# A change to a kernel

A Trainium2 kernel in Tile. Each change is traced through the code before it is run; then its result is given, and at the end why.

## The inputs

From the reference program:

~~~python
kernel_name = 'mk_recurrent_d1_jaxref_r4_d0d26a'
~~~

The reference program's inputs, by name, type and shape:

~~~text
L0_attn_x: float32 [16, 512, 256]
L0_attn_v_w: float32 [256, 256]
L0_attn_v_b: float32 [256]
L0_attn_out_w: float32 [256, 256]
L0_attn_out_b: float32 [256]
L0_attn_qmod_w: float32 [256, 16]
L0_attn_qmod_b: float32 [16]
L0_attn_kmod_w: float32 [256, 16]
L0_attn_kmod_b: float32 [16]
L0_attn_gate_w: float32 [256, 256]
L0_attn_gate_b: float32 [256]
L0_attn_mod_w: float32 [256, 128]
L0_attn_mod_b: float32 [128]
L0_attn_mod_basis: float32 [8, 16, 16]
L0_attn_freqs: float32 [16, 16, 8, 2]
L0_attn_amps: float32 [16, 16, 8]
L0_attn_phases: float32 [16, 16, 8]
L0_attn_cq_w: float32 [256, 128]
L0_attn_ck_w: float32 [256, 128]
L0_attn_ffn_w1: float32 [256, 1024]
L0_attn_ffn_b1: float32 [1024]
L0_attn_ffn_w2: float32 [1024, 256]
L0_attn_ffn_b2: float32 [256]
L0_attn_ln1_g: float32 [256]
L0_attn_ln1_b: float32 [256]
L0_attn_ln2_g: float32 [256]
L0_attn_ln2_b: float32 [256]
L0_ffn_w_gate: float32 [704, 256]
L0_ffn_w_up: float32 [704, 256]
L0_ffn_w_down: float32 [256, 704]
~~~

## The kernel

This version passes the check below.

~~~python
import math
from contextlib import ExitStack
import numpy as np
import concourse.bass as bass
import concourse.tile as tile
from concourse import mybir
from concourse.masks import make_identity
from concourse._compat import with_exitstack
F32 = mybir.dt.float32
I32 = mybir.dt.int32
F32R = mybir.dt.float32r
AF = mybir.ActivationFunctionType
ALU = mybir.AluOpType
AX = mybir.AxisListType
PSUM = bass.MemoryType.PSUM
DRAM = bass.MemoryType.DRAM
B, S, D = 16, 512, 256
H, M, W, R = 16, 16, 8, 8
HD = D // H
I_FF = 704
D_FF = 4 * D
ALPHA, MIX, STEP_A = 3.0, 0.15, 6.0
P = 128
NT = S // P
NC = D // P
CR = 8
SLOT = 32
VS = HD + 1
KS = 4 * CR + 4
KM = KS + 2
RV = 640
NEG = -1.0e30
LN_EPS = 1e-5
ROUND = 12582912.0
TURN = 6.283185
LEVEL = 6291456.0
EXPONENT = 0x7F800000
UNDER = 1.0 + 2.0**-22
@with_exitstack
def tile_block(ctx: ExitStack, tc: tile.TileContext, a: dict, pos: bass.AP, win: bass.AP, out: bass.AP):
    nc = tc.nc
    in_order = mybir.DependencyInfo(mybir.DependencyClass.NoSync, mybir.DependencyReason.DATA)
    class InOrder:
        def __init__(self, engine, fixed):
            self.engine, self.fixed, self.last = engine, fixed, None
        def follow(self, i):
            if self.fixed:
                if self.last is not None:
                    tc.add_manual_dep(i.ins, self.last.name, in_order, reason="order of an engine")
                self.last = i.ins
            return i
        def __getattr__(self, name):
            op = getattr(self.engine, name)
            return lambda *args, **kw: self.follow(op(*args, **kw))
    pe, dve = InOrder(nc.tensor, True), InOrder(nc.vector, False)
    def row_to_partitions(pool, src, n, name, eng=None):
        t = pool.tile([P, n], F32, name=name, tag=name)
        (eng or nc.sync).dma_start(out=t, in_=src.partition_broadcast(P))
        return t
    keep = ctx.enter_context(tc.tile_pool(name="keep", bufs=1))
    dram = ctx.enter_context(tc.tile_pool(name="scratch", bufs=1, space=DRAM))
    rstd = [keep.tile([P, NT], F32, name=f"rs{b}", tag=f"rs{b}") for b in range(B)]
    nmr = [keep.tile([P, NT], F32, name=f"nmr{b}", tag=f"nmr{b}") for b in range(B)]
    ident = keep.tile([P, P], F32, name="ident", tag="ident")
    make_identity(nc, ident)
    mhalf = keep.tile([P, NT], F32, name="mhalf", tag="mhalf")
    nc.gpsimd.memset(mhalf, -0.5)
    rv = dram.tile([B, H, RV], F32, name="rv", tag="rv")
    sb = ctx.enter_context(tc.tile_pool(name="sb", bufs=1))
    ps_m = ctx.enter_context(tc.tile_pool(name="ps_m", bufs=1, space=PSUM))
    ps_s = ctx.enter_context(tc.tile_pool(name="ps_s", bufs=1, space=PSUM))
    ps_c = ctx.enter_context(tc.tile_pool(name="ps_c", bufs=1, space=PSUM))
    ps = ctx.enter_context(tc.tile_pool(name="ps", bufs=3, space=PSUM))
    def load_x(b):
        t = sb.tile([P, NT, D + 2], F32, name=f"x_{b}", tag="x", bufs=2)
        nc.sync.dma_start(out=t[:, :, :D], in_=a["x"][b].rearrange("(t p) d -> p t d", p=P))
        return t
    def statistics(mv, src):
        st = sb.tile([P, nc.vector.BN_STATS_DIM], F32, name="st", tag="st", bufs=2)
        dve.bn_stats(st, src)
        dve.bn_aggr(mv, st)
    def inverse_deviation(rs, var):
        nc.gpsimd.tensor_scalar(rs, var, LN_EPS, None, ALU.add)
        nc.gpsimd.tensor_tensor(rs, rs, mhalf[:, : rs.shape[1]], ALU.pow)
    def statistics_of(b, x):
        for t in range(NT):
            statistics(x[:, t, D : D + 2], x[:, t, :D])
        inverse_deviation(rstd[b], x[:, :, D + 1])
        nc.gpsimd.tensor_scalar(nmr[b], x[:, :, D], -1.0, None, ALU.mult)
        nc.gpsimd.tensor_tensor(nmr[b], nmr[b], rstd[b], ALU.mult)
    def layernorm(src, mean, rs, gain, bias):
        dve.scalar_tensor_tensor(src, src, mean, gain, ALU.subtract, ALU.mult)
        dve.scalar_tensor_tensor(src, src, rs, bias, ALU.mult, ALU.add)
    x_first = load_x(0)
    FR = 2 * 32 + H
    pos_sb = sb.tile([FR, S], F32, name="pos_sb", tag="ct0")
    fr = sb.tile([FR, M * W], F32, name="fr", tag="xqT")
    fr2 = sb.tile([H, M * W, 2], F32, name="fr2", tag="sl", bufs=2)
    dve.memset(pos_sb, 0.0)
    dve.memset(fr, 0.0)
    nc.sync.dma_start(out=fr2, in_=a["freqs"].rearrange("h m w c -> h (m w) c"))
    nc.sync.dma_start(out=fr[64:FR, :], in_=a["phases"].rearrange("h m w -> h (m w)"))
    for c in range(3):
        nc.sync.dma_start(out=pos_sb[32 * c : 32 * c + H, :], in_=pos[c].partition_broadcast(H))
    wq = keep.tile([P, NC, P], F32, name="wq", tag="wq")
    wk = keep.tile([P, NC, P], F32, name="wk", tag="wk")
    wm = keep.tile([P, NC, 64], F32, name="wm", tag="wm")
    m_bias = keep.tile([64, 1], F32, name="m_bias", tag="m_bias")
    wv = keep.tile([P, NC, D], F32, name="wv", tag="wv")
    wo = keep.tile([P, NC, D], F32, name="wo", tag="wo")
    nc.gpsimd.memset(wm, 0.0)
    nc.gpsimd.memset(m_bias, 0.0)
    for w, name in ((wq, "cq_w"), (wk, "ck_w")):
        nc.scalar.dma_start(out=w, in_=a[name].rearrange("(c p) n -> p c n", p=P))
    for at, name in ((0, "qmod"), (32, "kmod")):
        nc.scalar.dma_start(out=wm[:, :, at : at + H], in_=a[name + "_w"].rearrange("(c p) n -> p c n", p=P))
        nc.scalar.dma_start(out=m_bias[at : at + H, :], in_=a[name + "_b"].rearrange("(h o) -> h o", o=1))
    nc.scalar.dma_start(out=wv, in_=a["v_w"].rearrange("(c p) n -> p c n", p=P))
    NF = D_FF // P
    w1 = keep.tile([P, NC, D_FF], F32, name="w1", tag="w1")
    w2 = keep.tile([P, NF, D], F32, name="w2", tag="w2")
    fb1 = keep.tile([P, NF], F32, name="fb1", tag="fb1")
    sums = keep.tile([P, P], F32R, name="sums", tag="sums")
    rows = keep.tile([P, 3, D], F32R, name="rows", tag="rows")
    NI = (I_FF + P - 1) // P
    i_rows = [min(P, I_FF - i * P) for i in range(NI)]
    wgT = keep.tile([P, NC, I_FF], F32, name="wgT", tag="wgT")
    wuT = keep.tile([P, NC, I_FF], F32, name="wuT", tag="wuT")
    wdT = keep.tile([P, NI, D], F32, name="wdT", tag="wdT")
    v_aug = [keep.tile([P, NT, H, VS], F32, name=f"va{i}", tag=f"va{i}") for i in range(2)]
    def fp4_stages(dst, src, n, width):
        nb = width // 16
        widest = D if width <= D else I_FF
        def temporary(name, columns):
            return sb.tile([P, widest // columns], F32, name=f"{name}{widest}", tag=f"{name}{widest}")[
                :n, : width // columns
            ]
        amax, scale, inv = (temporary(x, 16) for x in ("amax", "scale", "inv"))
        m = temporary("m", 1)
        def blocks(t):
            return t.rearrange("p (n k) -> p n k", k=16)
        def per_block(t):
            return t.unsqueeze(2).to_broadcast([n, nb, 16])
        dve.tensor_reduce(amax, blocks(src), AX.X, ALU.max, apply_absolute_value=True)
        dve.tensor_scalar(inv, amax, UNDER / 6.0, UNDER * 1e-12, ALU.mult, ALU.max)
        dve.reciprocal(inv, inv)
        nc.gpsimd.tensor_tensor(blocks(dst), blocks(src), per_block(inv), ALU.mult)
        nc.gpsimd.tensor_scalar(scale, amax, 1.0 / 6.0, 1e-12, ALU.mult, ALU.max)
        yield
        dve.tensor_scalar(m.bitcast(I32), dst.bitcast(I32), EXPONENT, None, ALU.bitwise_and)
        dve.tensor_scalar(m, m, 1.0, LEVEL, ALU.max, ALU.mult)
        yield
        dve.tensor_tensor(dst, dst, m, ALU.add)
        yield
        dve.tensor_tensor(dst, dst, m, ALU.subtract)
        nc.gpsimd.tensor_tensor(blocks(dst), blocks(dst), per_block(scale), ALU.mult)
    def fp4(dst, src, n, width):
        for _ in fp4_stages(dst, src, n, width):
            pass
    def bank(name):
        return ps.tile([P, 512], F32, name=name, tag="mm")
    mm = pe.matmul
    def turn(dst, src, one=ident):
        pe.transpose(dst, src, one)
    mask = sb.tile([P, S], F32, name="mask", tag="mask")
    nc.gpsimd.memset(mask, 0.0)
    nc.gpsimd.affine_select(
        out=mask[:, S - P :], in_=mask[:, S - P :], pattern=[[-1, P]], compare_op=ALU.is_ge, fill=NEG,
        base=P - 1, channel_multiplier=-1,
    )
    q_d = [dram.tile([H, KS, S], F32, name=f"q_d{i}", tag=f"q_d{i}") for i in range(2)]
    k_d = [dram.tile([H, KM, S], F32, name=f"k_d{i}", tag=f"k_d{i}") for i in range(2)]
    units = sb.tile([2 * H, S], F32, name="units", tag="junk")
    dve.memset(units, 1.0)
    own = 4 * CR
    for i in range(2):
        for image, at in ((q_d[i], own + 2), (k_d[i], own), (k_d[i], own + 4)):
            nc.sync.dma_start(out=image[:, at : at + 2, :], in_=units)
    cp = ps_c.tile([P, S], F32, name="cp", tag="cp")
    dve.memset(cp, 0.0)
    xns, vas, gates = {}, {}, {}
    later = []
    def caught_up():
        while later:
            later.pop(0)()
    SHARED = (((0, 0),), ((1, 0), (3, 384)), ((2, 0),))
    def biased(acc, i, lhs, rhs):
        mm(acc, sums, rows[:, i, :], start=True, stop=False)
        for c in range(len(lhs)):
            mm(acc, lhs[c], rhs[c], start=False, stop=(c == len(lhs) - 1))
    def project(b, x):
        xn = sb.tile([P, NT, D], F32, name=f"xn_{b}", tag="xn", bufs=3)
        xns[b] = xn
        for t in range(NT):
            nc.scalar.activation(
                xn[:, t, :], x[:, t, :D], AF.Identity, bias=nmr[b][:, t : t + 1], scale=rstd[b][:, t : t + 1]
            )
        xnT = sb.tile([P, NC, S], F32, name=f"xnT_{b}", tag="xnT")
        for c in range(NC):
            tp = bank(f"xtp_{b}_{c}")
            for t in range(NT):
                turn(tp[:, t * P : (t + 1) * P], xn[:, t, c * P : (c + 1) * P])
            if b == 0:
                nc.scalar.activation(xnT[:, c, :], tp, AF.Copy, accum_out=pooled_first[:, c : c + 1])
            else:
                nc.scalar.copy(xnT[:, c, :], tp)
            yield 0.43
        def halves(name, tag):
            return tuple(
                sb.tile([P, S], F32R, name=f"{name}_{half}_{b}", tag=t, bufs=n)
                for half, t, n in (("hi", "hi", 2), ("lo", tag, 1))
            )
        def split(acc, hi, lo, flip, scale, bias, places):
            step = slice(None, None, -1) if flip else slice(None)
            if bias is None:
                nc.scalar.activation(hi[:, step], acc, AF.Copy, scale=scale)
                op, by = ALU.mult, scale
            else:
                nc.scalar.activation(hi[:, step], acc, AF.Identity, bias=bias)
                op, by = ALU.add, bias
            def rest():
                dve.scalar_tensor_tensor(lo[:, step], acc, by, hi[:, step].bitcast(F32), op, ALU.subtract)
                for half, to in zip((hi, lo), places):
                    for place in to:
                        nc.sync.dma_start(out=place, in_=half.bitcast(F32))
            later.append(rest)
        def projected(w, n):
            acc = bank(f"qk_{b}_{w.name}")
            for c in range(NC):
                mm(acc[:n], w[:, c, :], xnT[:, c, :], start=(c == 0), stop=(c == NC - 1))
            return acc
        qi, ki = q_d[b % 2], k_d[b % 2]
        def content(image, *which):
            return [image[:, CR * i : CR * (i + 1), :] for i in which]
        acc = projected(wq, P)
        split(acc, *halves("q", "hT" if b > 1 else "lo"), True, MIX / math.sqrt(8.0), None, (content(qi, 0, 1), content(qi, 2, 3)))
        yield 1.71
        acc = projected(wk, P)
        split(acc, *halves("k", "lo"), False, 1.0, None, (content(ki, 0, 2), content(ki, 1, 3)))
        yield 1.71
        acc = projected(wm, 64)
        hi, lo = halves("m", "lo")
        for p0, image, at, flip in ((0, qi, own, True), (32, ki, own + 2, False)):
            part = slice(p0, p0 + H)
            split(acc[part], hi[part], lo[part], flip, 1.0, m_bias[part, :], [[image[:, at + i, :]] for i in range(2)])
        yield 1.71
        va = v_aug[b % 2]
        vas[b] = va
        for t in range(NT):
            vp = bank(f"vp_{b}_{t}")
            biased(
                vp[:, :D], 0, [xnT[:, c, t * P : (t + 1) * P] for c in range(NC)], [wv[:, c, :] for c in range(NC)]
            )
            nc.scalar.copy(va[:, t, :, 0:HD], vp[:, :D].rearrange("p (h d) -> p h d", d=HD))
            yield 0.96
    def operands(b, g):
        qs, ks = [], []
        for pair in range(2):
            qT = sb.tile([P, S], F32R, name=f"qT_{b}_{g}_{pair}", tag="qT", bufs=4)
            kT = sb.tile([P, S], F32R, name=f"kT_{b}_{g}_{pair}", tag="kT", bufs=4)
            for i in range(2):
                h = 4 * g + 2 * pair + i
                nc.sync.dma_start(out=qT[64 * i : 64 * i + KS, :].bitcast(F32), in_=q_d[b % 2][h])
                nc.sync.dma_start(out=kT[64 * i : 64 * i + KM, :].bitcast(F32), in_=k_d[b % 2][h])
            qs.append(qT)
            ks.append(kT)
        mx = sb.tile([P, 4, NT], F32, name=f"mx_{b}_{g}", tag="mx", bufs=2)
        return qs, ks, mx
    def maxima(b, g, ops, step, pair):
        qs, ks, mx = ops
        acc = ps_m.tile([P, 2, S], F32, name=f"ms_{b}_{g}_{pair}_{step}", tag="ms")
        for t, at in SHARED[step]:
            n = S - t * P
            for i in range(2):
                p0 = 64 * i
                mm(
                    acc[:, i, at : at + n],
                    qs[pair][p0 : p0 + KS, t * P : (t + 1) * P],
                    ks[pair][p0 : p0 + KS, :n],
                    start=True,
                    stop=True,
                    skip_group_check=True,
                )
        for t, at in SHARED[step]:
            n = S - t * P
            for i in range(2):
                junk = sb.tile([P, S], F32, name=f"junk_{b}_{g}_{pair}_{i}_{t}", tag="junk")
                dve.tensor_tensor_reduce(
                    junk[:, :n], acc[:, i, at : at + n], mask[:, S - n :], 1.0, -3.0e38, ALU.add, ALU.max,
                    mx[:, 2 * pair + i, t : t + 1],
                )
    def subtracted(b, g, ops):
        qs, ks, mx = ops
        n = 4 * NT
        mp = bank(f"mp_{b}_{g}")
        turn(mp[:n, :P], mx.rearrange("p h t -> p (h t)"))
        hi = sb.tile([n, P], F32R, name=f"mhi_{b}_{g}", tag="mhi")
        lo = sb.tile([n, P], F32R, name=f"mlo_{b}_{g}", tag="mlo")
        nc.scalar.activation(hi, mp[:n, :P], AF.Copy, scale=-1.0)
        dve.scalar_tensor_tensor(lo, mp[:n, :P], -1.0, hi.bitcast(F32), ALU.mult, ALU.subtract)
        for pair in range(2):
            for i, half in enumerate((hi, lo)):
                nc.sync.dma_start(
                    out=qs[pair][KS + i :: 64, :].bitcast(F32).rearrange("h (t p) -> h t p", p=P),
                    in_=half[2 * pair * NT : 2 * (pair + 1) * NT, :].bitcast(F32),
                )
    def table_of(b, g):
        table = sb.tile([P, 4, S], F32, name=f"table_{b}_{g}", tag="table", bufs=2)
        line = rv[b, 4 * g, :]
        nc.sync.dma_start(out=table, in_=bass.AP(line.tensor, line.offset, [[1, P], [RV, 4], [1, S]]))
        return table
    def weights(b, g, ops, table, where, step, pair):
        qs, ks, mx = ops
        width = sum(S - j * P for j, at in SHARED[step])
        if pair == 0:
            pr = sb.tile([P, 4, width], F32, name=f"pr_{b}_{g}_{step}", tag=f"pr{step}", bufs=2 if step == 0 else 1)
            for j, at in SHARED[step]:
                where[j] = pr[:, :, at : at + S - j * P]
            where[NT + step] = pr
        pr = where[NT + step]
        acc = ps_s.tile([P, 2, S], F32, name=f"ws_{b}_{g}_{pair}_{step}", tag="ws")
        for j, at in SHARED[step]:
            n = S - j * P
            for i in range(2):
                p0 = 64 * i
                mm(
                    acc[:, i, at : at + n],
                    ks[pair][p0 : p0 + KM, j * P : (j + 1) * P],
                    qs[pair][p0 : p0 + KM, :n],
                    start=True,
                    stop=True,
                    skip_group_check=True,
                )
        nc.scalar.activation(pr[:, 2 * pair : 2 * pair + 2, :], acc[:, :, :width], AF.Exp)
        mine = slice(2 * pair, 2 * pair + 2)
        for j, at in SHARED[step]:
            part = where[j][:, mine, :]
            nc.gpsimd.tensor_tensor(part, part, table[:, mine, j * P :], ALU.mult)
    def context(b, g, where):
        for j in range(NT):
            n = S - j * P
            for i in range(4):
                mm(
                    cp[SLOT * i : SLOT * i + VS, :n],
                    vas[b][:, j, 4 * g + i, :],
                    where[j][:, i, :],
                    start=(j == 0),
                    stop=(j == NT - 1),
                    skip_group_check=True,
                )
        ct = sb.tile([P, S], F32, name=f"ct_{b}_{g}", tag=f"ct{g}")
        nc.scalar.copy(ct[:, ::-1], cp)
        return ct
    def output(b, h, cts, half, mv):
        cTs = {}
        def normal(t):
            tp = bank(f"ctp_{b}_{t}").rearrange("p (h s) -> p h s", s=SLOT)
            for g in range(H // 4):
                turn(tp[:, 4 * g : 4 * g + 4, :].rearrange("p h s -> p (h s)"), cts[g][:, t * P : (t + 1) * P])
            rinv = sb.tile([P, H], F32, name=f"rinv_{b}_{t}", tag="rinv", bufs=2)
            dve.reciprocal(rinv, tp[:, :, HD])
            cx = sb.tile([P, H, HD], F32, name=f"cx_{b}_{t}", tag="cx", bufs=3)
            dve.tensor_tensor(cx, tp[:, :, 0:HD], rinv.unsqueeze(2).to_broadcast([P, H, HD]), ALU.mult)
            return cx.rearrange("p h d -> p (h d)")
        def turned(t, cx):
            t2 = bank(f"ct2_{b}_{t}")
            for c in range(NC):
                turn(t2[:, c * P : (c + 1) * P], cx[:, c * P : (c + 1) * P])
            cTs[t] = sb.tile([P, D], F32, name=f"cT_{b}_{t}", tag="cx", bufs=3)
            nc.scalar.copy(cTs[t], t2[:, :D])
        def product(t):
            op = bank(f"op_{b}_{t}")
            cT = cTs[t]
            biased(op[:, :D], 1, [cT[:, c * P : (c + 1) * P] for c in range(NC)], [wo[:, c, :] for c in range(NC)])
            later.append(lambda: add(t, op))
        def add(t, op):
            dve.tensor_tensor(h[:, t, :], op[:, :D], h[:, t, :], ALU.add)
            statistics(mv[:, t, :], h[:, t, :])
        first, second = 2 * half, 2 * half + 1
        cx = normal(first)
        yield 0.43
        cx2 = normal(second)
        yield 0.43
        turned(first, cx)
        yield 0.21
        turned(second, cx2)
        yield 0.21
        product(first)
        yield 0.96
        product(second)
        yield 0.96
    def normalised(b, h, half, mv):
        rs = sb.tile([P, 2], F32, name=f"rs1_{b}_{half}", tag="rs1")
        inverse_deviation(rs, mv[:, 2 * half : 2 * half + 2, 1])
        for i in range(2):
            t = 2 * half + i
            layernorm(h[:, t, :], mv[:, t, 0:1], rs[:, i : i + 1], g1, b1)
    def turned_h(b, h, half):
        hT = sb.tile([P, NC, 2 * P], F32, name=f"hT_{b}_{half}", tag="hT")
        tp = bank(f"htp_{b}_{half}")
        for c in range(NC):
            for t in range(2):
                turn(tp[:, (2 * c + t) * P : (2 * c + t + 1) * P], h[:, 2 * half + t, c * P : (c + 1) * P])
        nc.scalar.copy(hT.rearrange("p c t -> p (c t)"), tp)
        return hT
    def expand(b, half, hT):
        acts = []
        for f in range(NF):
            fp = bank(f"f1_{b}_{half}_{f}")
            for c in range(NC):
                mm(fp[:, : 2 * P], w1[:, c, f * P : (f + 1) * P], hT[:, c, :], start=(c == 0), stop=(c == NC - 1))
            act = sb.tile([P, 2 * P], F32, name=f"act_{b}_{half}_{f}", tag="act", bufs=NF + 2)
            nc.scalar.activation(act, fp[:, : 2 * P], AF.Gelu, bias=fb1[:, f : f + 1])
            acts.append(act)
        return acts
    def contract(b, h, half, acts, mv):
        def add(t, f2):
            dve.tensor_tensor(h[:, t, :], f2[:, :D], h[:, t, :], ALU.add)
            statistics(mv[:, t, :], h[:, t, :])
        for t in range(2 * half, 2 * half + 2):
            f2 = bank(f"f2_{b}_{t}")
            at = (t % 2) * P
            mm(f2[:, :D], sums, rows[:, 2, :], start=True, stop=False)
            for f in range(NF):
                mm(f2[:, :D], acts[f][:, at : at + P], w2[:, f, :], start=False, stop=(f == NF - 1))
                if f % 2:
                    yield 0.88
            later.append(lambda t=t, f2=f2: add(t, f2))
    def finish(b, h, half, mv, gated):
        rs = sb.tile([P, 2], F32, name=f"rs2_{b}_{half}", tag="rs2")
        inverse_deviation(rs, mv[:, 2 * half : 2 * half + 2, 1])
        for i in range(2):
            t = 2 * half + i
            layernorm(h[:, t, :], mv[:, t, 0:1], rs[:, i : i + 1], g2, b2)
            xr = sb.tile([P, D], F32, name=f"xr_{b}_{t}", tag="xr", bufs=2)
            nc.sync.dma_start(out=xr, in_=a["x"][b, t * P : (t + 1) * P, :])
            gt = gated[:, t, :]
            nc.gpsimd.tensor_tensor(gt, gt, h[:, t, :], ALU.mult)
            nc.gpsimd.tensor_tensor(gt, gt, xr, ALU.add)
            nc.sync.dma_start(out=out[b, t * P : (t + 1) * P, :], in_=gt)
    HI = I_FF // 2
    def quantised(b, t):
        xq = sb.tile([P, D], F32, name=f"xq_{b}_{t}", tag="xq", bufs=2)
        return xq, fp4_stages(xq, xns[b][:, t, :], P, D)
    def turned_x(b, t, xq):
        tp = bank(f"xqtp_{b}_{t}")
        for c in range(NC):
            turn(tp[:, c * P : (c + 1) * P], xq[:, c * P : (c + 1) * P])
        xqT = sb.tile([P, D], F32, name=f"xqT_{b}_{t}", tag="xqT")
        nc.scalar.copy(xqT, tp[:, :D])
        return xqT
    def hidden(b, t, xqT):
        hid = sb.tile([P, I_FF], F32, name=f"hid_{b}_{t}", tag="hid", bufs=2)
        for s in range(2):
            cut = slice(s * HI, (s + 1) * HI)
            if s == 0:
                both = ps_s.tile([P, 2, S], F32, name=f"gu_{b}_{t}", tag="ws")
                gp, up = both[:, 0, :], both[:, 1, :]
            else:
                gp, up = bank(f"gp_{b}_{t}"), bank(f"up_{b}_{t}")
            for wT, acc in ((wgT, gp), (wuT, up)):
                for c in range(NC):
                    mm(
                        acc[:, :HI],
                        xqT[:, c * P : (c + 1) * P],
                        wT[:, c, cut],
                        start=(c == 0),
                        stop=(c == NC - 1),
                    )
            sl = sb.tile([P, HI], F32, name=f"sl_{b}_{t}_{s}", tag="sl", bufs=2)
            nc.scalar.activation(sl, gp[:, :HI], AF.Silu)
            dve.tensor_tensor(hid[:, cut], up[:, :HI], sl, ALU.mult)
        return hid, fp4_stages(hid, hid, P, I_FF)
    def turned_hidden(b, t, hq):
        hqT = sb.tile([P, NI, P], F32, name=f"hqT_{b}_{t}", tag="hqT")
        for first, count in ((0, 4), (4, 2)):
            tp = bank(f"hqtp_{b}_{t}_{first}")
            for i in range(count):
                n = i_rows[first + i]
                turn(tp[:n, i * P : (i + 1) * P], hq[:, (first + i) * P : (first + i) * P + n])
            full = sum(i_rows[first + i] == P for i in range(count))
            nc.scalar.copy(hqT[:, first : first + full, :].rearrange("p i t -> p (i t)"), tp[:, : full * P])
            if full < count:
                n = i_rows[first + full]
                nc.scalar.copy(hqT[:n, first + full, :], tp[:n, full * P : (full + 1) * P])
        return hqT
    def gate(b, t, hqT):
        dp = bank(f"dp_{b}_{t}")
        for i in range(NI):
            n = i_rows[i]
            mm(dp[:, :D], hqT[:n, i, :], wdT[:n, i, :], start=(i == 0), stop=(i == NI - 1))
        nc.scalar.activation(gates[b][:, t, :], dp[:, :D], AF.Silu)
    class Work:
        def __init__(self, pieces):
            self.pieces, self.left = pieces, 0.0
        def spend(self, budget):
            self.left += budget
            while self.left > 0.0:
                cost = next(self.pieces, None)
                if cost is None:
                    break
                self.left -= cost
    def take(pieces, count):
        for _ in range(count):
            yield next(pieces)
    amps_rows = sb.tile([H, M * W], F32, name="amps_rows", tag="mhi")
    nc.scalar.dma_start(out=amps_rows, in_=a["amps"].rearrange("h m w -> h (m w)"))
    def early(n, name):
        return sb.tile([P, D], F32, name=name, tag="act", bufs=NF + 2)[:n]
    gw = [early(P, f"gw{c}") for c in range(NC)]
    mw = early(P, "mw").rearrange("p (c n) -> p c n", c=NC)
    gb = early(B, "gb")
    mb = sb.tile([P, 1], F32, name="mb", tag="mb")
    basis = sb.tile([P, M], F32, name="basis", tag="basis")
    window = sb.tile([P, S], F32, name="window", tag="hT")
    zeros = sb.tile([P, 2, RV - S], F32, name="zeros", tag="mlo")
    for c in range(NC):
        nc.scalar.dma_start(out=gw[c], in_=a["gate_w"][c * P : (c + 1) * P, :])
    nc.scalar.dma_start(out=mw, in_=a["mod_w"].rearrange("(c p) n -> p c n", p=P))
    plain = sb.tile([1, 3, D], F32, name="plain", tag="pr1")
    low = sb.tile([1, 3, D], F32R, name="low", tag="hqT")
    for i, name in enumerate(("v_b", "out_b", "ffn_b2")):
        nc.scalar.dma_start(out=plain[:, i, :], in_=a[name].rearrange("(o n) -> o n", o=1))
    dve.memset(rows.bitcast(F32), 0.0)
    dve.memset(sums.bitcast(F32), 1.0)
    statistics_of(0, x_first)
    nc.scalar.copy(rows[0:1], plain)
    dve.tensor_tensor(low, plain, rows[0:1].bitcast(F32), ALU.subtract)
    nc.sync.dma_start(out=rows[1:2].bitcast(F32), in_=low.bitcast(F32))
    for t in v_aug:
        nc.gpsimd.memset(t, 1.0)
    pooled_first = sb.tile([P, NC], F32, name="pooled_first", tag="pooled_first")
    x_second = load_x(1)
    def raw_weights(name, parts):
        t = sb.tile([P, I_FF], F32, name=name, tag="hid", bufs=2)
        for to, cut, src in parts:
            nc.sync.dma_start(out=t[to, cut], in_=src)
        return t
    every = slice(0, P)
    def gate_and_up_weights():
        last, half = 5 * P, I_FF - 5 * P
        both = ((a["w_gate"], wgT), (a["w_up"], wuT))
        turning = None
        for i in range(6):
            if i < 4:
                (src, wT), first = both[i % 2], i // 2 * 2
                parts = [(every, slice(k * D, (k + 1) * D), src[(first + k) * P : (first + k + 1) * P, :]) for k in range(2)]
                places = [(wT[:, :, first * P : (first + 2) * P], 0, 2 * P)]
            elif i == 4:
                parts = [(every, slice(k * D, (k + 1) * D), both[k][0][last - P : last, :]) for k in range(2)]
                places = [(both[k][1][:, :, last - P : last], k * P, P) for k in range(2)]
            else:
                parts = [(slice(k * half, (k + 1) * half), slice(0, D), both[k][0][last:, :]) for k in range(2)]
                places = [(both[k][1][:, :, last:], k * half, half) for k in range(2)]
            width = D if i == 5 else 2 * D
            raw = raw_weights(f"raw_{i}", parts)
            fp4(raw[:, :width], raw[:, :width], P, width)
            if turning is not None:
                turn_weights(*turning)
            turning = (i, raw, width, places)
            yield 0.43
        turn_weights(*turning)
        yield 0.2
    def turn_weights(i, raw, width, places):
        tp = bank(f"wtp_{i}")
        rows_ = width // NC
        for k in range(width // D):
            for c in range(NC):
                turn(tp[:, c * rows_ + k * P : c * rows_ + (k + 1) * P], raw[:, k * D + c * P : k * D + (c + 1) * P])
        for to, at, n in places:
            nc.scalar.copy(to, tp[:, :width].rearrange("p (c n) -> p c n", c=NC)[:, :, at : at + n])
    gate_and_up = gate_and_up_weights()
    next(gate_and_up)
    beginning = project(0, x_first)
    for _ in take(beginning, 5):
        caught_up()
    ops = operands(0, 0)
    def banded(name, free, pattern, base, width):
        t = sb.tile([P] + free, F32, name=name, tag=name)
        nc.gpsimd.memset(t, 1.0)
        nc.gpsimd.affine_select(
            out=t, in_=t, pattern=pattern, compare_op=ALU.is_ge, fill=0.0, base=base, channel_multiplier=1
        )
        nc.gpsimd.affine_select(
            out=t, in_=t, pattern=[[-k, n] for k, n in pattern], compare_op=ALU.is_ge, fill=0.0,
            base=width - 1 - base, channel_multiplier=-1,
        )
        return t
    of_head = banded("of_head", [H // 2], [[-M, H // 2]], 0, M)
    of_mod = banded("of_mod", [H], [[-R, H]], 0, R)
    of_gate = banded("of_gate", [2, 2 * M], [[M * W, 2], [-W, 2 * M]], 0, W)
    nc.gpsimd.dma_start(out=gb, in_=a["gate_b"].partition_broadcast(B))
    nc.gpsimd.dma_start(out=mb, in_=a["mod_b"].rearrange("(p o) -> p o", o=1))
    for r in range(R):
        nc.gpsimd.dma_start(out=basis[r::R, :], in_=a["mod_basis"][r])
    nc.gpsimd.dma_start(out=window, in_=win.partition_broadcast(P))
    nc.gpsimd.memset(zeros, 0.0)
    nc.gpsimd.dma_start(
        out=rv.rearrange("b h u -> (b h) u").rearrange("(p n) u -> p n u", n=2)[:, :, S:RV], in_=zeros
    )
    own_rows = sb.tile([FR, H], F32, name="own_rows", tag="mdT")
    dve.memset(own_rows, 0.0)
    for c in range(3):
        at = slice(32 * c, 32 * c + H)
        nc.scalar.copy(own_rows[at, :], ident[at, at])
        if c < 2:
            nc.scalar.copy(fr[at, :], fr2[:, :, c])
    nc.scalar.activation(pos_sb, pos_sb, AF.Copy, scale=1.0 / (2.0 * math.pi))
    frs = sb.tile([FR, H, M * W], F32, name="frs", tag="pr0", bufs=2)
    dve.tensor_tensor(
        frs, fr.unsqueeze(1).to_broadcast([FR, H, M * W]), own_rows.unsqueeze(2).to_broadcast([FR, H, M * W]), ALU.mult
    )
    ap = bank("amps_ps")
    turn(ap[:, :H], amps_rows, ident[:H, :H])
    amp = sb.tile([P, H, 2 * M], F32, name="amp", tag="junk")
    dve.tensor_tensor(
        amp.rearrange("p (k e) q -> p k e q", e=2),
        ap[:, :H].rearrange("p (k e) -> p k e", e=2).unsqueeze(3).to_broadcast([P, H // 2, 2, 2 * M]),
        of_gate.unsqueeze(1).to_broadcast([P, H // 2, 2, 2 * M]),
        ALU.mult,
    )
    mod = early(P, "mod").rearrange("p (h m) -> p h m", m=M)
    dve.tensor_tensor(
        mod, basis.unsqueeze(1).to_broadcast([P, H, M]), of_mod.unsqueeze(2).to_broadcast([P, H, M]), ALU.mult
    )
    def gate_tables(first, n, pT):
        md = bank(f"md_{first}")
        for c in range(NC):
            mm(md[:, :n], mw[:, c, :], pT[:, c, :], start=(c == 0), stop=(c == NC - 1))
        yield 0.5
        mdT = sb.tile([P, B], F32, name=f"mdT_{first}", tag="mdT")
        dve.tensor_scalar(mdT[:, :n], md[:, :n], mb, None, ALU.add)
        gp = bank(f"gl_{first}")
        for c in range(NC):
            mm(gp[:n, : H * M], pT[:, c, :], gw[c], start=(c == 0), stop=False)
        mm(gp[:n, : H * M], mdT[:, :n], mod.rearrange("p h m -> p (h m)"), start=False, stop=True)
        flat = early(n, f"gl_{first}")
        gl = flat.rearrange("b (h m) -> b h m", m=M)
        dve.tensor_tensor(flat, gp[:n, : H * M], gb[:n], ALU.add)
        mx = sb.tile([B, H], F32, name=f"gmx_{first}", tag="gmx")[:n]
        dve.tensor_reduce(mx, gl, AX.X, ALU.max)
        dve.tensor_tensor(gl, gl, mx.unsqueeze(2).to_broadcast([n, H, M]), ALU.subtract)
        nc.scalar.activation(gl, gl, AF.Exp)
        sm = sb.tile([B, H], F32, name=f"gsm_{first}", tag="gsm")[:n]
        dve.tensor_reduce(sm, gl, AX.X, ALU.add)
        dve.reciprocal(sm, sm)
        dve.tensor_tensor(gl, gl, sm.unsqueeze(2).to_broadcast([n, H, M]), ALU.mult)
        yield 0.6
        gT = bank(f"gT_{first}")
        for c in range(2):
            turn(gT[:, c * B : c * B + n], flat[:, c * P : (c + 1) * P], ident[:n, :n])
        yield 0.2
        own = early(P, f"own_{first}").rearrange("p (c n) -> p c n", c=2)
        dens = sb.tile([P, 2, S], F32, name=f"dens_{first}", tag="table", bufs=2)
        rows_ = H // 2 * n
        for c in range(2):
            mine = own[:, c, :rows_]
            dve.tensor_tensor(
                mine.rearrange("p (h b) -> p h b", b=n),
                gT[:, c * B : c * B + n].unsqueeze(1).to_broadcast([P, H // 2, n]),
                of_head.unsqueeze(2).to_broadcast([P, H // 2, n]),
                ALU.mult,
            )
            kn = bank(f"kern_{first}_{c}")
            mm(kn[:rows_], mine, kernels[:, c, :], start=True, stop=True)
            nc.scalar.activation(dens[:rows_, c, :], kn[:rows_], AF.Sigmoid, scale=STEP_A)
            dve.scalar_tensor_tensor(
                dens[:rows_, c, :], dens[:rows_, c, :], ALPHA, window[:rows_], ALU.mult, ALU.mult
            )
        nc.scalar.activation(dens[:rows_], dens[:rows_], AF.Exp)
        for c in range(2):
            nc.sync.dma_start(
                out=rv[first : first + n, c * H // 2 : (c + 1) * H // 2, 0:S].rearrange("b h u -> h b u"),
                in_=dens[:rows_, c, :],
            )
    pT_first = sb.tile([P, NC, 1], F32, name="pT_first", tag="pT_first")
    dve.tensor_scalar(pT_first[:, :, 0], pooled_first, 1.0 / S, None, ALU.mult)
    kernels = sb.tile([P, 2, S], F32, name="kernels", tag="gated", bufs=2)
    tables = gate_tables(0, 1, pT_first)
    next(gate_and_up)
    kps = [bank(f"kernels_ps{c}") for c in range(2)]
    rests = {}
    for k in range(H // 2 + 1):
        if k < H // 2:
            pool, tag = ((ps_m, "ms"), (ps_s, "ws"))[k % 2]
            arg = pool.tile([P, 2, S], F32, name=f"arg{k}", tag=tag)
            for e in range(2):
                mm(arg[:, e, :], frs[:, 2 * k + e, :], pos_sb, start=True, stop=True)
            rests[k] = sb.tile([P, 2, S], F32, name=f"rest{k}", tag="table", bufs=2)
            dve.tensor_scalar(rests[k], arg, ROUND, None, ALU.add)
            dve.scalar_tensor_tensor(rests[k], rests[k], -ROUND, arg, ALU.add, ALU.subtract)
        if k in (1, 3, 5):
            next(tables)
        if k in (2, 4, 6, 8):
            next(gate_and_up)
        if k > 0:
            k -= 1
            tag, bufs = (("pr1", 1), ("gated", 2))[k % 2]
            sines = sb.tile([P, 2, S], F32, name=f"sines{k}", tag=tag, bufs=bufs)
            nc.scalar.activation(sines, rests[k], AF.Sin, scale=-TURN)
            acc, row = kps[k // 4], 2 * M * (k % 4)
            for e in range(2):
                mm(
                    acc[row : row + 2 * M, :], amp[:, 2 * k + e, :], sines[:, e, :],
                    start=(e == 0), stop=(e == 1), skip_group_check=True,
                )
            if k % 4 == 3:
                nc.scalar.copy(kernels[:, k // 4, :], acc)
    for _ in tables:
        pass
    for i in range(6):
        maxima(0, 0, ops, i // 2, i % 2)
        next(beginning, None)
    subtracted(0, 0, ops)
    xq, stages = quantised(0, 0)
    for _ in stages:
        pass
    def down_weights():
        for c in range(NC):
            raw = raw_weights(f"raw_d{c}", [(every, slice(0, I_FF), a["w_down"][c * P : (c + 1) * P, :])])
            for _ in fp4_stages(raw, raw, P, I_FF):
                yield 0.3
            yield 0.3
            for first, count in ((0, 4), (4, 2)):
                tp = bank(f"wtp_d{c}_{first}")
                for i in range(count):
                    n = i_rows[first + i]
                    turn(tp[:n, i * P : (i + 1) * P], raw[:, (first + i) * P : (first + i) * P + n])
                full = sum(i_rows[first + i] == P for i in range(count))
                cols = slice(c * P, (c + 1) * P)
                nc.scalar.copy(
                    wdT[:, first : first + full, cols], tp[:, : full * P].rearrange("p (i n) -> p i n", n=P)
                )
                if full < count:
                    n = i_rows[first + full]
                    nc.scalar.copy(wdT[:n, first + full, cols], tp[:n, full * P : (full + 1) * P])
            yield 1.3
    nc.scalar.dma_start(out=fb1, in_=a["ffn_b1"].rearrange("(c p) -> p c", p=P))
    for w, name in ((w1, "ffn_w1"), (w2, "ffn_w2")):
        nc.sync.dma_start(out=w, in_=a[name].rearrange("(c p) n -> p c n", p=P))
    g1 = row_to_partitions(keep, a["ln1_g"], D, "g1")
    b1 = row_to_partitions(keep, a["ln1_b"], D, "b1")
    g2 = row_to_partitions(keep, a["ln2_g"], D, "g2")
    b2 = row_to_partitions(keep, a["ln2_b"], D, "b2")
    nc.sync.dma_start(out=wo, in_=a["out_w"].rearrange("(c p) n -> p c n", p=P))
    pooled = early(B - 1, "pooled")
    seconds, spread = {}, {}
    def read(b):
        statistics_of(b, seconds[b])
        spread[b] = sb.tile([P, NT, B - 1], F32, name=f"spread_{b}", tag="spread", bufs=6)
        nc.gpsimd.memset(spread[b], 0.0)
        nc.gpsimd.tensor_copy(spread[b][:, :, b - 1], rstd[b])
    def pool_of(b):
        acc = bank(f"pooled_{b}")[: B - 1]
        for t in range(NT):
            mm(acc[:, : D + 1], spread[b][:, t, :], seconds[b][:, t, : D + 1], start=(t == 0), stop=(t == NT - 1))
        shift = sb.tile([B, 1], F32, name=f"shift_{b}", tag="shift")[: B - 1]
        nc.scalar.copy(shift, acc[:, D : D + 1])
        if b == 1:
            dve.tensor_scalar(pooled, acc[:, :D], shift, None, ALU.subtract)
        else:
            dve.scalar_tensor_tensor(pooled, acc[:, :D], shift, pooled, ALU.subtract, ALU.add)
    def means(first, last):
        for b in range(first, last + 1):
            if b + 1 < B:
                read(b + 1)
            pool_of(b)
            if b + 2 < B:
                seconds[b + 2] = load_x(b + 2)
            yield 1.8
    def gates_of_rest():
        tp = bank("pooled_tp")
        for c in range(NC):
            turn(tp[:, c * B : c * B + B - 1], pooled[:, c * P : (c + 1) * P], ident[: B - 1, : B - 1])
        pT = sb.tile([P, NC, B - 1], F32, name="pT", tag="pT")
        nc.scalar.activation(
            pT, tp[:, : NC * B].rearrange("p (c b) -> p c b", b=B)[:, :, : B - 1], AF.Copy, scale=1.0 / S
        )
        yield from gate_tables(1, B - 1, pT)
    seconds[1] = x_second
    read(1)
    seconds[2] = load_x(2)
    STEPS = 4 * B
    BURSTS = 6
    waiting, hq, cts, turned_hs, acts, coming, mv = None, None, [], {}, {}, None, None
    stages = iter(())
    dve.fixed = True
    for s in range(STEPS + NT):
        b, g = divmod(s, H // 4)
        old = b - 1
        attends, has_old = s < STEPS, b > 0
        following = divmod(s + 1, H // 4) if s + 1 < STEPS else None
        if waiting is not None:
            cts.append(context(*waiting))
            waiting = None
        def pieces():
            nonlocal coming, mv
            if g == 0:
                if b + 1 < B:
                    coming = project(b + 1, x_second if b == 0 else load_x(b + 1))
                    yield from take(coming, 2)
                if has_old:
                    mv = sb.tile([P, NT, 2], F32, name=f"mv1_{old}", tag="mv1")
                    leaving = output(old, xns[old], cts[:4], 0, mv)
                    yield from take(leaving, 1)
                    if b + 1 < B:
                        yield from take(coming, 1)
                    yield from take(leaving, 2)
                    if b + 1 < B:
                        yield from take(coming, 1)
                    yield from leaving
                    if not attends:
                        yield from output(old, xns[old], cts[:4], 1, mv)
                else:
                    yield from gate_and_up
                    yield from take(coming, 2)
                    yield from down_weights()
            elif g == 1:
                if has_old and attends:
                    leaving = output(old, xns[old], cts[:4], 1, mv)
                    yield from take(leaving, 1)
                    if b + 1 < B:
                        yield from take(coming, 1)
                    yield from take(leaving, 2)
                    if b + 1 < B:
                        yield from take(coming, 1)
                    yield from leaving
                if b + 1 < B:
                    yield from take(coming, 1 if has_old else 3)
                if has_old:
                    turned_hs[0] = turned_h(old, xns[old], 0)
                    yield 0.43
                else:
                    yield from means(1, 5)
            elif has_old:
                if g == 2:
                    mv = sb.tile([P, NT, 2], F32, name=f"mv2_{old}", tag="mv2")
                    if b + 1 < B:
                        yield from coming
                yield from contract(old, xns[old], g - 2, acts[g - 2], mv)
                if g == 2:
                    turned_hs[1] = turned_h(old, xns[old], 1)
                    yield 0.43
            else:
                if g == 2:
                    yield from coming
                yield from means(5 * g - 4, 5 * g)
                if g == 3:
                    yield from gates_of_rest()
        if attends and g == 0:
            gates[b] = sb.tile([P, NT, D], F32, name=f"gated_{b}", tag="gated", bufs=2)
        work = Work(pieces())
        budget = (7.5, 7.3, 9.5, 7.1)[g] / BURSTS
        if attends:
            table, where = table_of(b, g), {}
            if following:
                ahead = operands(*following)
            for i in range(BURSTS):
                if following:
                    maxima(*following, ahead, i // 2, i % 2)
                weights(b, g, ops, table, where, i // 2, i % 2)
                next(stages, None)
                caught_up()
                work.spend(budget)
            waiting = (b, g, where)
        for _ in stages:
            pass
        for _ in work.pieces:
            caught_up()
        caught_up()
        if has_old and (g == 1 or not attends):
            cts = cts[4:]
        if attends:
            xqT = turned_x(b, g, xq)
        if hq is not None:
            hqT = turned_hidden(*before, hq)
        if following:
            subtracted(*following, ahead)
        if following:
            xq, stages = quantised(*following)
            next(stages)
        if has_old and g in (1, 2):
            acts[g - 1] = expand(old, g - 1, turned_hs[g - 1])
        if hq is not None:
            gate(*before, hqT)
            hq = None
        if has_old:
            if g < 2:
                for half in (g,) if attends else (0, 1) if g == 0 else ():
                    normalised(old, xns[old], half, mv)
            else:
                finish(old, xns[old], g - 2, mv, gates[old])
        for _ in stages:
            pass
        if attends:
            hq, stages = hidden(b, g, xqT)
            next(stages)
            before = (b, g)
            ops = ahead
_ATTN = [
    "x", "v_w", "v_b", "out_w", "out_b", "qmod_w", "qmod_b", "kmod_w", "kmod_b", "gate_w", "gate_b",
    "mod_w", "mod_b", "mod_basis", "freqs", "amps", "phases", "cq_w", "ck_w", "ffn_w1", "ffn_b1",
    "ffn_w2", "ffn_b2", "ln1_g", "ln1_b", "ln2_g", "ln2_b",
]
_INS = {f"L0_attn_{n}": n for n in _ATTN} | {f"L0_ffn_{n}": n for n in ("w_gate", "w_up", "w_down")}
def _shape_constants():
    d = np.arange(S - 1, -1, -1).astype(np.float32)
    p1 = d / np.float32(S)
    p2 = np.sign(d) * np.sqrt(d + np.float32(1e-6)) / np.float32(math.sqrt(S))
    pos = np.stack([p1, p2, np.ones_like(d)]).astype(np.float32)
    win = np.exp(-(d**2) / np.float32(2.0 * (S / 4.0) ** 2)).astype(np.float32)
    return pos, win
def kernel(**inputs):
    import concourse.bacc as _bacc
    from concourse.bass_utils import run_bass_kernel_spmd as _run
    nc = _bacc.Bacc("TRN2", target_bir_lowering=False, num_devices=1)
    arrays, args = {}, {}
    def add(name, value):
        value = np.ascontiguousarray(value)
        arrays[f"in_{name}_dram"] = value
        return nc.dram_tensor(
            f"in_{name}_dram", value.shape, mybir.dt.from_np(value.dtype), kind="ExternalInput"
        ).ap()
    for name, short in _INS.items():
        args[short] = add(name, inputs[name])
    pos, win = (add(n, v) for n, v in zip(("pos", "win"), _shape_constants()))
    out = nc.dram_tensor("out_0_dram", (B, S, D), F32, kind="ExternalOutput").ap()
    with tile.TileContext(nc) as tc:
        tile_block(tc, args, pos, win, out)
    r = _run(nc, [arrays], core_ids=[0])
    return r.results[0]["out_0_dram"]
~~~

## The check

Each version is built for the chip and then run in the instruction-level simulator with its race detector on. The run must end, and the outputs must be finite and agree with the reference within bounds. A version can fail by a data race, a semaphore race, a deadlock, NaN or inf, wrong values, a read of memory that it has not written, or a refusal by the build. The simulator fills memory that was never written with NaN and refuses most reads of bytes that still belong to an earlier tile. Tile gives a tile its slot at its first write; tiles of one tag take their slots in the order in which the code first writes them, while other ready work may be reordered; a deadlock over slots is found when the kernel is built.

## Change 1, to the kernel above

~~~diff
--- before.py
+++ after.py
@@ -71,8 +71,9 @@
     ps_s = ctx.enter_context(tc.tile_pool(name="ps_s", bufs=1, space=PSUM))
     ps_c = ctx.enter_context(tc.tile_pool(name="ps_c", bufs=1, space=PSUM))
     ps = ctx.enter_context(tc.tile_pool(name="ps", bufs=3, space=PSUM))
-    def load_x(b):
-        t = sb.tile([P, NT, D + 2], F32, name=f"x_{b}", tag="x", bufs=2)
+    def load_x(b, t=None):
+        if t is None:
+            t = sb.tile([P, NT, D + 2], F32, name=f"x_{b}", tag="x", bufs=2)
         nc.sync.dma_start(out=t[:, :, :D], in_=a["x"][b].rearrange("(t p) d -> p t d", p=P))
         return t
     def statistics(mv, src):
@@ -432,7 +433,7 @@
         for i in range(2):
             t = 2 * half + i
             layernorm(h[:, t, :], mv[:, t, 0:1], rs[:, i : i + 1], g2, b2)
-            xr = sb.tile([P, D], F32, name=f"xr_{b}_{t}", tag="xr", bufs=2)
+            xr = sb.tile([P, D], F32, name=f"xr_{b}_{t}", tag="xr", bufs=1)
             nc.sync.dma_start(out=xr, in_=a["x"][b, t * P : (t + 1) * P, :])
             gt = gated[:, t, :]
             nc.gpsimd.tensor_tensor(gt, gt, h[:, t, :], ALU.mult)
@@ -440,7 +441,7 @@
             nc.sync.dma_start(out=out[b, t * P : (t + 1) * P, :], in_=gt)
     HI = I_FF // 2
     def quantised(b, t):
-        xq = sb.tile([P, D], F32, name=f"xq_{b}_{t}", tag="xq", bufs=2)
+        xq = sb.tile([P, D], F32, name=f"xq_{b}_{t}", tag="xq", bufs=3)
         return xq, fp4_stages(xq, xns[b][:, t, :], P, D)
     def turned_x(b, t, xq):
         tp = bank(f"xqtp_{b}_{t}")
@@ -453,7 +454,7 @@
         hid = sb.tile([P, I_FF], F32, name=f"hid_{b}_{t}", tag="hid", bufs=2)
         for s in range(2):
             cut = slice(s * HI, (s + 1) * HI)
-            if s == 0:
+            if s == 1:
                 both = ps_s.tile([P, 2, S], F32, name=f"gu_{b}_{t}", tag="ws")
                 gp, up = both[:, 0, :], both[:, 1, :]
             else:
@@ -736,8 +737,6 @@
                     nc.scalar.copy(wdT[:n, first + full, cols], tp[:n, full * P : (full + 1) * P])
             yield 1.3
     nc.scalar.dma_start(out=fb1, in_=a["ffn_b1"].rearrange("(c p) -> p c", p=P))
-    for w, name in ((w1, "ffn_w1"), (w2, "ffn_w2")):
-        nc.sync.dma_start(out=w, in_=a[name].rearrange("(c p) n -> p c n", p=P))
     g1 = row_to_partitions(keep, a["ln1_g"], D, "g1")
     b1 = row_to_partitions(keep, a["ln1_b"], D, "b1")
     g2 = row_to_partitions(keep, a["ln2_g"], D, "g2")
@@ -760,13 +759,19 @@
             dve.tensor_scalar(pooled, acc[:, :D], shift, None, ALU.subtract)
         else:
             dve.scalar_tensor_tensor(pooled, acc[:, :D], shift, pooled, ALU.subtract, ALU.add)
+    def load_ahead(b):
+        place = None
+        if b % 4 > 1:
+            place = (w1, w2)[b % 2].rearrange("p c n -> p (c n)")[:, : NT * (D + 2)]
+            place = place.rearrange("p (t d) -> p t d", t=NT)
+        seconds[b] = load_x(b, place)
     def means(first, last):
         for b in range(first, last + 1):
-            if b + 1 < B:
-                read(b + 1)
+            if b + 2 < B:
+                read(b + 2)
             pool_of(b)
-            if b + 2 < B:
-                seconds[b + 2] = load_x(b + 2)
+            if b + 4 < B:
+                load_ahead(b + 4)
             yield 1.8
     def gates_of_rest():
         tp = bank("pooled_tp")
@@ -779,11 +784,22 @@
         yield from gate_tables(1, B - 1, pT)
     seconds[1] = x_second
     read(1)
-    seconds[2] = load_x(2)
+    for b in (2, 3, 4):
+        load_ahead(b)
+    read(2)
     STEPS = 4 * B
     BURSTS = 6
     waiting, hq, cts, turned_hs, acts, coming, mv = None, None, [], {}, {}, None, None
-    stages = iter(())
+    xqs = {0: xq}
+    def quantise(s):
+        xqs[s], stages = quantised(*divmod(s, H // 4))
+        yield from stages
+    def in_turn(*runs):
+        runs = list(runs)
+        while runs:
+            for run in list(runs):
+                if next(run, run) is run:
+                    runs.remove(run)
     dve.fixed = True
     for s in range(STEPS + NT):
         b, g = divmod(s, H // 4)
@@ -859,44 +875,42 @@
                 if following:
                     maxima(*following, ahead, i // 2, i % 2)
                 weights(b, g, ops, table, where, i // 2, i % 2)
-                next(stages, None)
                 caught_up()
                 work.spend(budget)
             waiting = (b, g, where)
-        for _ in stages:
-            pass
         for _ in work.pieces:
             caught_up()
         caught_up()
         if has_old and (g == 1 or not attends):
             cts = cts[4:]
         if attends:
-            xqT = turned_x(b, g, xq)
+            xqT = turned_x(b, g, xqs.pop(s))
         if hq is not None:
             hqT = turned_hidden(*before, hq)
         if following:
             subtracted(*following, ahead)
-        if following:
-            xq, stages = quantised(*following)
-            next(stages)
+        runs, gating = [], (before, hqT) if hq is not None else None
+        hq = None
+        if attends:
+            hq, stages = hidden(b, g, xqT)
+            runs.append(stages)
+            before = (b, g)
+            ops = ahead
+        if gating:
+            gate(*gating[0], gating[1])
         if has_old and g in (1, 2):
             acts[g - 1] = expand(old, g - 1, turned_hs[g - 1])
-        if hq is not None:
-            gate(*before, hqT)
-            hq = None
+        wanted = {1: (s + 1, s + 2), 2: (s + 2, s + 3)}.get(g, ()) if s > 0 else ()
+        if s == 0:
+            wanted = (1,)
+        runs.append(stage for q in wanted if q < STEPS for stage in quantise(q))
+        in_turn(*runs)
         if has_old:
             if g < 2:
                 for half in (g,) if attends else (0, 1) if g == 0 else ():
                     normalised(old, xns[old], half, mv)
             else:
                 finish(old, xns[old], g - 2, mv, gates[old])
-        for _ in stages:
-            pass
-        if attends:
-            hq, stages = hidden(b, g, xqT)
-            next(stages)
-            before = (b, g)
-            ops = ahead
 _ATTN = [
     "x", "v_w", "v_b", "out_w", "out_b", "qmod_w", "qmod_b", "kmod_w", "kmod_b", "gate_w", "gate_b",
     "mod_w", "mod_b", "mod_basis", "freqs", "amps", "phases", "cq_w", "ck_w", "ffn_w1", "ffn_b1",
~~~

### Trace

1. The diff in order.
   - `load_x` takes an optional destination instead of a tag "x" tile.
   - "xr" drops to bufs=1 and "xq" rises to bufs=3. Both are [P, D] F32.
   - `hidden` uses the "ws" PSUM pair for s == 1 and "mm" banks for s == 0.
   - The DMA loop that filled `w1` and `w2` from `ffn_w1` and `ffn_w2` is removed.
   - `load_ahead` places x tiles with b % 4 > 1 inside `w1` or `w2`.
   - `means` reads two batches ahead and loads four ahead. The preamble loads 2, 3 and 4 and reads 2.
   - `xqs`, `quantise` and `in_turn` replace the single `xq, stages`.
   - The end of each step is reordered: `hidden`, `gate`, `expand`, then the interleaved quantisations.

2. Space. "xr" loses one 1024-byte slot and "xq" gains one 1024-byte slot, so the sum is unchanged. `load_ahead` allocates nothing when it uses `w1` or `w2`.

3. Is the borrowed view legal? `w1` is [P, 2, 1024] and `w2` is [P, 8, 256], so each flattens to 2048 columns. The view takes `NT * (D + 2)` = 4 * 258 = 1032 columns and splits them as (t d). It lies inside the tile, and the DMA fills 256 of each 258 columns. `statistics` writes the other two, which are `x[:, t, D : D + 2]`.

4. Loads ahead, first trips. x_2 goes to `w1`, x_3 to `w2`, and x_4 to the "x" slot of x_0. The four activations of `project(0, x_first)` read x_0 before its first yield, and `take(beginning, 5)` has already run them, so x_0 can be released. `means` with b=1 does `read(3)`, `pool_of(1)` and `load_ahead(5)`. x_5 takes the slot of x_1, whose last readers are `project(1, x_second)`, traced at s=0, and `pool_of(1)`. With b=2, `pool_of(2)` precedes `load_ahead(6)` into `w1`, and Tile orders that overwrite after the reads. The last load is x_15 at b=11. `read(b)` for b up to 15 comes two trips before `pool_of(b)`. No slot cycle appears here.

5. "spread" has six slots. At most three are live: b, b+1 and b+2. This closes.

6. Quantisation schedule. `xqs = {0: xq}`. s=0 pops 0 and produces 1. s=1 pops 1 and produces 2 and 3. s=2 pops 2 and produces 4 and 5, leaving 3, 4 and 5 live in three slots. s=3 and s=4 pop 3 and 4. s=5 pops 5 and produces 6 and 7; s=6 pops 6 and produces 8 and 9. Every pop has its key. At the end s=62 asks for 64 and 65, and `if q < STEPS` drops both.

7. Does `quantise(4)` at s=2 have its source? It reads `xns[1]`, which `project(1, ...)` wrote at s=0 before its first yield. The later in-place use of `xns[1]` as `h` starts at s=8, after step 7 has been quantised at s=5. "xn" has three slots for b+1, b and b-1, which is enough.

8. `in_turn`: `next(run, run) is run` is true only on exhaustion, since the stages yield None. The last remainder of each `fp4_stages` also runs, so `hq` is complete before the next `turned_hidden`. At s >= STEPS, `attends` is false and `hq` was set to None after `gating` was formed, so the final gate still runs once.

9. PSUM in `hidden`. For s == 0, `gp` and `up` take two of the three "mm" banks, and Silu and the multiply release them. The following "mm" requests (`dp`, then `expand`) come after these readers in code order. For s == 1, the "ws" tile is a fresh two-bank tile, last used by `weights`, whose Exp reads it. `up[:, :HI]` is one PSUM operand and `sl` is in SBUF, which is legal on VectorE. Each half-accumulation starts with start=True in its own bank.

10. "xr" with one slot: the next load waits for the gpsimd add that reads the previous one. That add needs only `gt` and `xr`, so this costs time and forms no cycle.

11. Who writes the weights now? `w1` and `w2` are declared in `keep`. Their only fill was `for w, name in ((w1, "ffn_w1"), (w2, "ffn_w2"))`, and the diff deletes it. Is there a replacement after `means` has finished at s=3? `gates_of_rest`, `pieces`, the preamble and the end of each step contain none. The names "ffn_w1" and "ffn_w2" remain only in `_ATTN`. The sole writers of `w1` are now `load_x` through `place`, plus the statistics columns.

12. Follow the first weight reader. At s=5 (b=1, g=1), `expand(0, 0, turned_hs[0])` runs `mm(fp[:, : 2 * P], w1[:, c, f * P : (f + 1) * P], hT[:, c, :], ...)`. For c=0 the flat columns 0..1023 hold x values from batch 14, the last b with b % 4 == 2. For c=1, f=0 the flat columns are 1024..1151. Only those below 1032 were ever written, so 1032..1151 have never been written. `keep` has bufs=1 and `w1` has its own tag, so no earlier tile left bytes there under that name.

13. The simulator fills those bytes with NaN, and the matmul streams them as the stationary operand. If nothing refused that read, the resulting `fp` rows would be NaN, pass through Gelu into `acts`, and reach `h` in `contract`. `w2[:, f, :]` has the same gap: flat columns from 1032 on cover nearly all of f=4 and all of f=5..7. Even the written part holds x values rather than FFN weights, so the values would be wrong as well.

14. Weighing. The x staging, the slot rotation, the new quantisation order and the PSUM swap all hold on the printed lines. The missing fill of `w1` and `w2` is certain on every schedule. It is first met at the c=1 matmul of `expand` at s=5, as a read of never-written SBUF. The forecast is failure by reading unwritten memory.

Verdict before the run: it reads memory that it has not written, or goes out of bounds (chance of passing: 2 in 100).

### Result

The version read memory that it had not written, or went out of bounds.

~~~text
RuntimeError: Attempt to read data for sbuf tensor w1_142 (id: 50) accessed memory that's partially uninitialized
~~~

## Trying a fix

Steps 11 and 12 of the trace found this fault: `w1_142` in the message is `w1`, first read as weights by `expand` at s=5, with columns 1032 onward unwritten because its fill was deleted. The same deleted loop left `w2` without its weights.

~~~diff
--- before.py
+++ after.py
@@ -863,4 +863,6 @@
                 yield from means(5 * g - 4, 5 * g)
                 if g == 3:
+                    for w, name in ((w1, "ffn_w1"), (w2, "ffn_w2")):
+                        nc.sync.dma_start(out=w, in_=a[name].rearrange("(c p) n -> p c n", p=P))
                     yield from gates_of_rest()
         if attends and g == 0:
~~~

Both fills come after `means(11, 15)`, whose `pool_of(14)` and `pool_of(15)` are the last reads of the x tiles in `w1` and `w2`, and before `expand` at s=5. Tile makes each fill wait for those reads. No tile or slot is added. The remaining risk is a fault in the reordered steps from s=5 on, which the stop hid; the recounted slots for xq, act and hid close. Chance of passing: 88 in 100.

The patched version passed the check.

The run confirms that the two restored fills close the fault; the patched version was not run on a chip. The patch cures it: the staging of x and the new order of the steps stay, and the early fill of `w1` and `w2`, which the change had given up, stays given up. The fill of `w1` could also stand in `means` right after `pool_of(14)`. The two fills were tested only together.

## Why change 1 failed

The bytes that a tile lends as staging hold the tile's own data only if a load of them is issued after the last staged read and before the first read of that data. The bytes that it does not lend need a load only at some point before their first read. The rule follows from the code: `expand` and `contract` take `w1` and `w2` as FFN weights. Before the change the preamble loaded both whole, and nothing else wrote them.

By the code a chip would be harmed too: it would multiply by x values and leftover SBUF bytes instead of the FFN weights.

The trace in hindsight. The forecast was right, and by the real cause. Step 11 decided it, by finding the deleted fill without a replacement; step 12 located the first bad read. Step 12 is loose in one detail: of flat columns 0..1023, six (256, 257, 514, 515, 772, 773) hold statistics, not x values, which changes nothing in the verdict.

The patched version keeps the x staging, the three "xq" slots, `in_turn` and the swapped PSUM halves, so the checks in steps 3 to 10 hold as far as the simulator shows. The gap in `w2` and the wrong weight values, named in step 13, are cured by the same inserted loop.

To carry over. When a change lends a persistent weight tile as staging and removes its original load, look for a new load of the lent bytes after their last staged reader and before the first weight reader, and for a load of the other bytes anywhere before that reader, and compare the staged column count with what that reader covers.
